# Start-up and tail rework: first input block loaded in two halves, constants built on GpSimd, activation table warmed early, last output copy shared between ScalarE and VectorE

A Trainium2 kernel in raw Bass, reviewed for correctness before it was run.

## The reference

~~~python
import numpy as np
import jax
import jax.numpy as jnp
def _softmax(x, axis=-1):
    return jax.nn.softmax(x, axis=axis)
def _gelu(x):
    return jax.nn.gelu(x, approximate=True)
def _silu(x):
    return jax.nn.silu(x)
def _sigmoid(x):
    return jax.nn.sigmoid(x)
def _layernorm(x, axis=-1, eps=1e-05):
    m = jnp.mean(x, axis=axis, keepdims=True)
    v = jnp.var(x, axis=axis, keepdims=True)
    return (x - m) / jnp.sqrt(v + eps)
def _scatter_add(tgt, idx, src, axis=0):
    return tgt.at[idx].add(src)
def _segment_sum(src, seg, n):
    return jax.ops.segment_sum(src, seg, n)
kernel_name = 'mk_prb_d2_jaxref_r8_cd10b5'
def setup_inputs(seed: int=0):
    np.random.seed(seed)
    _w = jnp.asarray
    def _L0_attn_setup():
        import jax, jax.numpy as jnp
        import numpy as np
        EPS = 1e-15
        HEAD_DIM = 32
        PAD_VAL = 1.0
        key = jax.random.key(seed)
        k1, k2, k3, k4 = jax.random.split(key, 4)
        B, N, C = (2, 512, 256)
        s = 1.0 / np.sqrt(C).astype(np.float32)
        x = jax.random.normal(k1, (B, N, C), jnp.float32)
        w_qkv = jax.random.normal(k2, (3 * C, C), jnp.float32) * s
        w_proj = jax.random.normal(k3, (C, C), jnp.float32) * s
        b_proj = jax.random.normal(k4, (C,), jnp.float32) * 0.01
        return {'x': x, 'w_qkv': w_qkv, 'w_proj': w_proj, 'b_proj': b_proj}
    _L0_attn_in = _L0_attn_setup()
    def _L0_ffn_setup():
        import jax, jax.numpy as jnp
        import numpy as np
        B, S, D = (2, 256, 256)
        MOE_D = 176
        E = 16
        K = 6
        ALPHA = 0.001
        def _moe_forward(x, gate_w, w_gate, w_up, w_down):
            b, s, d = x.shape
            T = b * s
            h = x.reshape(T, d)
            logits = h @ gate_w.T
            scores = jax.nn.softmax(logits.astype(jnp.float32), axis=-1)
            topk_w, topk_idx = jax.lax.top_k(scores, K)
            cw = jnp.zeros((T, E), jnp.float32)
            cw = cw.at[jnp.arange(T)[:, None], topk_idx].add(topk_w)
            y = jnp.zeros((T, d), x.dtype)
            for e in range(E):
                g = h @ w_gate[e].T
                u = h @ w_up[e].T
                out = jax.nn.silu(g) * u @ w_down[e].T
                y = y + cw[:, e:e + 1].astype(x.dtype) * out
            counts = jnp.sum(jax.nn.one_hot(topk_idx.reshape(b, s * K), E, dtype=jnp.float32), axis=1)
            ce = counts * (E / (s * K))
            scores_bse = scores.reshape(b, s, E)
            aux = jnp.mean(jnp.sum(ce * scores_bse.mean(axis=1), axis=1)) * ALPHA
            return (y.reshape(b, s, d), aux)
        key = jax.random.key(seed)
        ks = jax.random.split(key, 5)
        sd = 1.0 / np.sqrt(D)
        sm = 1.0 / np.sqrt(MOE_D)
        return {'x': jax.random.normal(ks[0], (B, S, D), jnp.float32), 'gate_w': jax.random.normal(ks[1], (E, D), jnp.float32) * sd, 'w_gate': jax.random.normal(ks[2], (E, MOE_D, D), jnp.float32) * sd, 'w_up': jax.random.normal(ks[3], (E, MOE_D, D), jnp.float32) * sd, 'w_down': jax.random.normal(ks[4], (E, D, MOE_D), jnp.float32) * sm}
    _L0_ffn_in = _L0_ffn_setup()
    def _L1_attn_setup():
        import jax, jax.numpy as jnp
        import numpy as np
        DIM = 256
        HIDDEN = 512
        BATCH = 4
        SEQ = 256
        key = jax.random.key(seed)
        ks = jax.random.split(key, 4)
        scale_in = 1.0 / np.sqrt(DIM)
        scale_out = 1.0 / np.sqrt(HIDDEN)
        return {'x': jax.random.normal(ks[0], (BATCH, SEQ, DIM), dtype=jnp.float32), 'W_in': jax.random.normal(ks[1], (HIDDEN, DIM), dtype=jnp.float32) * scale_in, 'b_in': jnp.zeros((HIDDEN,), dtype=jnp.float32), 'W_out': jax.random.normal(ks[2], (DIM, HIDDEN), dtype=jnp.float32) * scale_out, 'b_out': jnp.zeros((DIM,), dtype=jnp.float32), 'gamma': jnp.ones((HIDDEN,), dtype=jnp.float32), 'beta': jnp.zeros((HIDDEN,), dtype=jnp.float32)}
    _L1_attn_in = _L1_attn_setup()
    def _L1_ffn_setup():
        import jax, jax.numpy as jnp
        import numpy as np
        B, S, H = (2, 128, 256)
        E, K, F = (8, 2, 176)
        N_SHARED = 2
        FS = F * N_SHARED
        ROUTED_SCALE = 1.0
        def _swiglu_mlp(x, wg, wu, wd):
            return jax.nn.silu(x @ wg.T) * (x @ wu.T) @ wd.T
        key = jax.random.key(seed)
        ks = jax.random.split(key, 8)
        def w(k, shape, fan_in):
            return jax.random.normal(k, shape, jnp.float32) * (1.0 / np.sqrt(fan_in))
        return {'hidden_states': jax.random.normal(ks[0], (B, S, H), jnp.float32), 'gate_weight': w(ks[1], (E, H), H), 'w_gate': w(ks[2], (E, F, H), H), 'w_up': w(ks[3], (E, F, H), H), 'w_down': w(ks[4], (E, H, F), F), 'sw_gate': w(ks[5], (FS, H), H), 'sw_up': w(ks[6], (FS, H), H), 'sw_down': w(ks[7], (H, FS), FS)}
    _L1_ffn_in = _L1_ffn_setup()
    _d = {'L0_attn_x': _L0_attn_in['x'], 'L0_attn_w_qkv': _L0_attn_in['w_qkv'], 'L0_attn_w_proj': _L0_attn_in['w_proj'], 'L0_attn_b_proj': _L0_attn_in['b_proj'], 'L0_ffn_gate_w': _L0_ffn_in['gate_w'], 'L0_ffn_w_gate': _L0_ffn_in['w_gate'], 'L0_ffn_w_up': _L0_ffn_in['w_up'], 'L0_ffn_w_down': _L0_ffn_in['w_down'], 'L1_attn_W_in': _L1_attn_in['W_in'], 'L1_attn_b_in': _L1_attn_in['b_in'], 'L1_attn_W_out': _L1_attn_in['W_out'], 'L1_attn_b_out': _L1_attn_in['b_out'], 'L1_attn_gamma': _L1_attn_in['gamma'], 'L1_attn_beta': _L1_attn_in['beta'], 'L1_ffn_gate_weight': _L1_ffn_in['gate_weight'], 'L1_ffn_w_gate': _L1_ffn_in['w_gate'], 'L1_ffn_w_up': _L1_ffn_in['w_up'], 'L1_ffn_w_down': _L1_ffn_in['w_down'], 'L1_ffn_sw_gate': _L1_ffn_in['sw_gate'], 'L1_ffn_sw_up': _L1_ffn_in['sw_up'], 'L1_ffn_sw_down': _L1_ffn_in['sw_down']}
    _x0 = _d['L0_attn_x']
    _d['L0_attn_x'] = jax.random.normal(jax.random.fold_in(jax.random.key(seed), 1), (4, 512, 256), dtype=_x0.dtype)
    del _x0
    return _d
def reference(L0_attn_x, L0_attn_w_qkv, L0_attn_w_proj, L0_attn_b_proj, L0_ffn_gate_w, L0_ffn_w_gate, L0_ffn_w_up, L0_ffn_w_down, L1_attn_W_in, L1_attn_b_in, L1_attn_W_out, L1_attn_b_out, L1_attn_gamma, L1_attn_beta, L1_ffn_gate_weight, L1_ffn_w_gate, L1_ffn_w_up, L1_ffn_w_down, L1_ffn_sw_gate, L1_ffn_sw_up, L1_ffn_sw_down):
    def _L0_attn_ref(x, w_qkv, w_proj, b_proj):
        import jax, jax.numpy as jnp
        import numpy as np
        EPS = 1e-15
        HEAD_DIM = 32
        PAD_VAL = 1.0
        B, N, C = x.shape
        d = HEAD_DIM
        h = C // d
        qkv = (x @ w_qkv.T).reshape(B, N, 3, C)
        q, k, v = (qkv[:, :, 0], qkv[:, :, 1], qkv[:, :, 2])
        def to_heads(t):
            return t.reshape(B, N, h, d).transpose(0, 2, 3, 1)
        q = jax.nn.relu(to_heads(q))
        k = jax.nn.relu(to_heads(k))
        v = to_heads(v)
        v_pad = jnp.pad(v, ((0, 0), (0, 0), (0, 1), (0, 0)), constant_values=PAD_VAL)
        vk = jnp.einsum('bhen,bhdn->bhed', v_pad, k)
        out = jnp.einsum('bhed,bhdn->bhen', vk, q)
        out = out[:, :, :-1] / (out[:, :, -1:] + EPS)
        out = out.reshape(B, C, N).transpose(0, 2, 1)
        return out @ w_proj.T + b_proj
    def _L0_ffn_ref(x, gate_w, w_gate, w_up, w_down):
        import jax, jax.numpy as jnp
        import numpy as np
        B, S, D = (2, 256, 256)
        MOE_D = 176
        E = 16
        K = 6
        ALPHA = 0.001
        def _moe_forward(x, gate_w, w_gate, w_up, w_down):
            b, s, d = x.shape
            T = b * s
            h = x.reshape(T, d)
            logits = h @ gate_w.T
            scores = jax.nn.softmax(logits.astype(jnp.float32), axis=-1)
            topk_w, topk_idx = jax.lax.top_k(scores, K)
            cw = jnp.zeros((T, E), jnp.float32)
            cw = cw.at[jnp.arange(T)[:, None], topk_idx].add(topk_w)
            y = jnp.zeros((T, d), x.dtype)
            for e in range(E):
                g = h @ w_gate[e].T
                u = h @ w_up[e].T
                out = jax.nn.silu(g) * u @ w_down[e].T
                y = y + cw[:, e:e + 1].astype(x.dtype) * out
            counts = jnp.sum(jax.nn.one_hot(topk_idx.reshape(b, s * K), E, dtype=jnp.float32), axis=1)
            ce = counts * (E / (s * K))
            scores_bse = scores.reshape(b, s, E)
            aux = jnp.mean(jnp.sum(ce * scores_bse.mean(axis=1), axis=1)) * ALPHA
            return (y.reshape(b, s, d), aux)
        y, _aux = _moe_forward(x, gate_w, w_gate, w_up, w_down)
        return y
    def _L1_attn_ref(x, W_in, b_in, W_out, b_out, gamma, beta):
        import jax, jax.numpy as jnp
        import numpy as np
        DIM = 256
        HIDDEN = 512
        BATCH = 4
        SEQ = 256
        u = jnp.einsum('bsd,hd->bsh', x, W_in) + b_in
        def step(state, u_t):
            s = jnp.tanh(u_t + state * gamma + beta)
            return (s, s)
        init = jnp.zeros((x.shape[0], W_in.shape[0]), dtype=x.dtype)
        _, states = jax.lax.scan(step, init, jnp.swapaxes(u, 0, 1))
        states = jnp.swapaxes(states, 0, 1)
        y = jnp.einsum('bsh,dh->bsd', states, W_out) + b_out
        return y
    def _L1_ffn_ref(hidden_states, gate_weight, w_gate, w_up, w_down, sw_gate, sw_up, sw_down):
        import jax, jax.numpy as jnp
        import numpy as np
        B, S, H = (2, 128, 256)
        E, K, F = (8, 2, 176)
        N_SHARED = 2
        FS = F * N_SHARED
        ROUTED_SCALE = 1.0
        def _swiglu_mlp(x, wg, wu, wd):
            return jax.nn.silu(x @ wg.T) * (x @ wu.T) @ wd.T
        b, s, h = hidden_states.shape
        x = hidden_states.reshape(-1, h)
        T = x.shape[0]
        logits = x.astype(jnp.float32) @ gate_weight.astype(jnp.float32).T
        scores = jax.nn.softmax(logits, axis=-1)
        topk_w, topk_idx = jax.lax.top_k(scores, K)
        topk_w = topk_w / (jnp.sum(topk_w, axis=-1, keepdims=True) + 1e-20)
        topk_w = topk_w * ROUTED_SCALE
        cw = jnp.zeros((T, E), jnp.float32).at[jnp.arange(T)[:, None], topk_idx].add(topk_w)
        g = jax.nn.silu(jnp.einsum('th,efh->tef', x, w_gate)) * jnp.einsum('th,efh->tef', x, w_up)
        expert_out = jnp.einsum('tef,ehf->teh', g, w_down)
        y = jnp.einsum('te,teh->th', cw, expert_out).reshape(b, s, h)
        y = y + _swiglu_mlp(x, sw_gate, sw_up, sw_down).reshape(b, s, h)
        return y
    x = L0_attn_x
    xn = _layernorm(x, axis=-1)
    x = x + _L0_attn_ref(xn, L0_attn_w_qkv, L0_attn_w_proj, L0_attn_b_proj) + _L0_ffn_ref(xn, L0_ffn_gate_w, L0_ffn_w_gate, L0_ffn_w_up, L0_ffn_w_down)
    xn = _layernorm(x, axis=-1)
    x = x + _L1_attn_ref(xn, L1_attn_W_in, L1_attn_b_in, L1_attn_W_out, L1_attn_b_out, L1_attn_gamma, L1_attn_beta) + _L1_ffn_ref(xn, L1_ffn_gate_weight, L1_ffn_w_gate, L1_ffn_w_up, L1_ffn_w_down, L1_ffn_sw_gate, L1_ffn_sw_up, L1_ffn_sw_down)
    return x
_drawn_inputs = setup_inputs
def setup_inputs(seed=0):
    import zlib
    import numpy as np
    out = dict(_drawn_inputs(seed))
    spreads = {'L1_attn_b_in': (0.0, 0.1),
     'L1_attn_b_out': (0.0, 0.1),
     'L1_attn_gamma': (1.0, 0.2),
     'L1_attn_beta': (0.0, 0.1)}
    factors = {'L0_attn_b_proj': 2.816}
    for name, (base, spread) in spreads.items():
        noise = np.random.default_rng([zlib.crc32(name.encode()), seed]).standard_normal(out[name].shape)
        drawn = base * np.exp(spread * noise) if base else spread * noise
        out[name] = jnp.asarray(drawn.astype(out[name].dtype))
    for name, factor in factors.items():
        out[name] = (out[name] * factor).astype(out[name].dtype)
    return out
~~~

## The kernel before

This version passed the check below.

Parts that the change does not touch are left out, as marked.

~~~python
import concourse.bass as bass
from concourse import mybir
from contextlib import ExitStack
P = 128
BATCH, SEQ, DIM = 4, 512, 256
KD = DIM // P
BLOCKS = SEQ // P
TILES = BLOCKS * BATCH
COLS = BATCH * P
HEAD = 32
EPS_ATTN = 1e-15
EPS_NORM = 1e-5
EPS_TOPK = 1e-20
FE = 176
E0, K0 = 16, 6
E1, K1, SHARED = 8, 2, 2
CH0 = E0 * FE // P
CH1 = -(-(E1 + SHARED) * FE // P)
CHUNKS = (CH0, CH1)
UNITS0, UNITS1 = FE // CH0, FE // (CH1 - 1)
UNITS_LAST = FE - (CH1 - 1) * UNITS1
UNITS_SHARED = P - E1 * UNITS1
SHARED_LAST = SHARED * FE - (CH1 - 1) * UNITS_SHARED
assert UNITS0 * CH0 == FE and E1 * UNITS_LAST + SHARED_LAST <= min(P, E0 * UNITS_LAST) and E0 * UNITS1 >= P
HIDDEN = 512
KH = HIDDEN // P
LANES = KH * BATCH
W_SCALE = 64.0
H_SCALE = 64.0
Y_DESCALE = 1.0 / (W_SCALE * H_SCALE)
PIECE = 768
QKV, MISC, CHUNK0, REC = 0, 2, 3, 3 + CH0
SLOTS = REC + 3
EARLY = 8
WARM_UP = 26
STEPS = 10
HALF = STEPS // 2
TICKS = -(-SEQ // STEPS)
SLOTS_T = TICKS * STEPS
SPLIT_AT = (0, 32, 64)
def build(nc, x, weights, consts, vectors, out):
    f32, f16, bf16, i32 = mybir.dt.float32, mybir.dt.float16, mybir.dt.bfloat16, mybir.dt.int32
    ALU, ACT, AX = mybir.AluOpType, mybir.ActivationFunctionType, mybir.AxisListType
    DS = bass.ds
    ctx = ExitStack()
    with ctx:
        def sb(name, shape, dt=f32):
            return ctx.enter_context(nc.sbuf_tensor(name, shape, dt))
        def sem(name):
            return ctx.enter_context(nc.semaphore(name))
        W = sb("W", [P, SLOTS, 2, PIECE], f16)
# ... lines 52 to 54 left out
        US = sb("US", [P, LANES, SLOTS_T + 8])
# ... lines 56 to 62 left out
        hl = sb("hl", [P, 2, COLS], f16)
        BD = sb("BD", [P, BATCH, 2, P])
        KS = sb("KS", [P, BATCH, 2, P // HEAD])
        rden = sb("rden", [P, BATCH * DIM // HEAD])
        zeros = sb("zeros", [P, COLS], bf16)
        sel = sb("sel", [P, 3, P], bf16)
        CS = sb("CS", [P, 3, COLS])
        cwT = sb("cwT", [P, 2, BLOCKS, COLS], bf16)
        cst = sb("cst", [P, 2 * P])
        identb = sb("identb", [P, P], bf16)
        vec = sb("vec", [P, 3 * KH + 2 * KD])
        ubias = sb("ubias", [P, KH])
        stats = sb("stats", [P, BATCH, 6])
        mv = sb("mv", [P, BATCH, 2])
        rstd = sb("rstd", [P, BATCH])
        var = sb("var", [P, BATCH])
        half_var = sb("half_var", [P, BATCH])
        guess = sb("guess", [P, BATCH], i32)
        gmax = sb("gmax", [P, BATCH])
        gsum = sb("gsum", [P, 2, BATCH])
        gexp = sb("gexp", [P, BLOCKS, BATCH, E0])
        gprob = sb("gprob", [P, BATCH, E0 + 8])
        grest = sb("grest", [P, BATCH, E0 + 8])
        gtop = sb("gtop", [P, BATCH, 8])
        cw3 = sb("cw3", [P, BATCH, P], bf16)
        ident, mask = cst[:, 0:P], cst[:, P:2 * P]
        def scratch(n, dt=f32):
            return scr[:, n:n + 2, :].rearrange("p a n -> p (a n)").bitcast(dt)
# ... lines 91 to 103 left out
        def bank(name):
            return ctx.enter_context(nc.psum_tensor(name, [P, 512], f32))
        G = bank("G")
        U = [bank("U0"), bank("U1")]
        C = bank("C")
        Y = [[bank("Y00"), bank("Y01")], [bank("Y10"), bank("Y11")]]
        SUM = P + 1
        IN_G = 2 * BATCH - 6
        kvsum = [(Y[0] + [G])[g // 3][:, (g % 3) * SUM:(g % 3 + 1) * SUM] for g in range(2 * BATCH)]
        x_loaded = [sem(f"x_loaded{j}") for j in range(BLOCKS)]
        consts_loaded = sem("consts_loaded")
        early_loaded = [sem(f"early_loaded{s}") for s in range(EARLY)]
        stage_loaded = [sem("stage_loaded0"), sem("stage_loaded1")]
        heads_split = sem("heads_split")
        pieces_split = sem("pieces_split")
        early_scaled = sem("early_scaled")
        sel_made = sem("sel_made")
        zeros_made = sem("zeros_made")
        ones_made = sem("ones_made")
        dve_order = sem("dve_order")
        pool_order = sem("pool_order")
        xn_done = sem("xn_done")
        xn_turned = sem("xn_turned")
        xhead_done = sem("xhead_done")
        xtail_done = sem("xtail_done")
        logits_done = sem("logits_done")
        shifted_done = sem("shifted_done")
        exp_done = sem("exp_done")
        cw_done = sem("cw_done")
        cw_turned = sem("cw_turned")
        cwT_done = sem("cwT_done")
        kv_done = sem("kv_done")
# ... lines 136 to 155 left out
        htail_done = sem("htail_done")
        down_done = sem("down_done")
        y_copied = sem("y_copied")
        y_turned = sem("y_turned")
        x_added = sem("x_added")
        u_done = sem("u_done")
        u_copied = sem("u_copied")
        u_in_ring = sem("u_in_ring")
        z_done = sem("z_done")
        state_done = sem("state_done")
        state_scaled_done = sem("state_scaled_done")
        state_head = sem("state_head")
        states_out = sem("states_out")
        out_stored = sem("out_stored")
        PHASES = [(0, j) for j in range(BLOCKS)] + [(1, j) for j in range(BLOCKS)]
        PAIRS = (CH0 // 2, CH1 // 2)
        FIRST_TICK = 7
        def chunks_before(layer, j):
            return j * CH0 if layer == 0 else BLOCKS * CH0 + j * CH1
        def tick_of(layer, j, k):
            pairs = (j * PAIRS[0] if layer == 0 else BLOCKS * PAIRS[0] + j * PAIRS[1]) + k
            return pairs - PAIRS[0] - FIRST_TICK
        def has_tick(layer, j, k):
            return 0 <= tick_of(layer, j, k) < TICKS
        def loads(layer, j, k):
            late = PAIRS[0] - 1
            if (layer, j) == (0, 0) and k < (SLOTS - EARLY) // 2:
                return 2, EARLY, 0
            if (layer, j) == (0, BLOCKS - 1) and k >= 1:
                return 1, SLOTS, 1
            if (layer, j) == (1, 0) and k < CH1 - late:
                return 1, SLOTS + late, 0
            return None
        SUM_COPY, SUM_TURN, NORM, NORM_TURN, INPUT_A, INPUT_B = 1, 2, 2, 4, 5, 6
        LOGITS, ROUTE, CW_TURN = 5, 6, 8
        LATE_CW_TURN = 4
        QUERY, DENOM, NUMER = 7, 8, 9
        O_TURN, PROJECT = 0, 2
        FIRST_DENOM, FIRST_NUMER, FIRST_O_TURN, FIRST_PROJECT = 1, 2, 3, 4
        EARLY_ROUTE = (2, 4, 6)
        SPREAD = (9, 5)
        SPREAD_LAST = 3
        STATES = 6
# ... lines 199 to 273 left out
        def slot_of(piece):
            return piece - SLOTS + CHUNK0 if isinstance(piece, int) and piece >= SLOTS else piece
        def spreads(phase, last):
            return phase + 1 + max(0, phase - BLOCKS) + last
        def turned_before(phase, last):
            if phase > BLOCKS + 1:
                return 2 * BLOCKS
            return min(2 * BLOCKS - 1, BLOCKS + phase - 1) if phase else 1
        def spread_before(r):
            if r == 2 * BLOCKS - 1:
                return spreads(BLOCKS + 1, True)
            return max(0, r - BLOCKS + 2) if r >= BLOCKS else min(r, 1)
        def spread_slot(phase, last):
            return CS[:, 2 if last else phase % 2, :]
        def states_ready(t):
            return 2 * (t // STEPS) + (1 if t % STEPS < HALF else 2)
        def head_cols(b, h):
            return slice((b * 2 + h) * (P // HEAD), (b * 2 + h + 1) * (P // HEAD))
        block = ctx.enter_context(nc.Block())
        @block.sync
        def _(sp):
            def load_x(j):
                sp.dma_start(xres[:, j, :, :], x[:, P * j:P * j + P, :].rearrange("b t d -> t b d"))\
                  .then_inc(x_loaded[j], 16)
            def load_early(s):
                sp.dma_start(early[:, s * PIECE:(s + 1) * PIECE], weights[s, :, :]).then_inc(early_loaded[s], 16)
            load_x(0)
            sp.dma_start(cst[:, :], consts).then_inc(consts_loaded, 16)
            sp.dma_start(vec[:, :], vectors).then_inc(consts_loaded, 16)
            for s in reversed(range(CHUNK0)):
                load_early(s)
            load_x(1)
            load_x(2)
            load_x(3)
            for s in range(CHUNK0, EARLY):
                load_early(s)
            for a in range(2):
                sp.dma_start(stage[:, a, :], weights[EARLY + a, :, :]).then_inc(stage_loaded[a], 16)
            with sp.Fori(EARLY // 2 + 1, (SLOTS + CH1) // 2) as r:
                for a in range(2):
                    sp.wait_ge(pieces_split, 2 * r + a - 1)
                    sp.dma_start(stage[:, a, :], weights[DS(2 * r + a, 1), :, :].rearrange("o p n -> (o p) n"))\
                      .then_inc(stage_loaded[a], 16)
            for j in range(BLOCKS):
                for half in range(2):
                    sp.wait_ge(x_added, 2 * (BLOCKS + j) + half + 1)
                    sp.dma_start(out[2 * half:2 * half + 2, P * j:P * j + P, :].rearrange("b t d -> t b d"),
                                 xres[:, j, 2 * half:2 * half + 2, :]).then_inc(out_stored, 16)
            sp.wait_ge(out_stored, 16 * 2 * BLOCKS)
        @block.tensor
        def _(pe):
            def weight(slot, part, off):
                return W[:, DS(slot, 1), part, off:off + P].rearrange("p o n -> p (o n)")
            PRODUCTS = ((0, 0), (0, 1), (1, 0))
# ... lines 328 to 335 left out
            def norm_turn(i, pair):
# ... lines 337 to 340 left out
                last.then_inc(xn_turned, 1)
            def logits(r, bank_):
                j, experts = r % BLOCKS, (E0, E1)[r // BLOCKS]
                off = 2 * DIM + (r // BLOCKS) * KD * E0
                pe.wait_ge(xtail_done, KD * (r + 1))
                for b in range(BATCH):
                    n = 0
                    for kd in range(KD):
                        for xp in range(2):
                            for wp in range(2):
                                last = nc.tensor.matmul(
                                    bank_[:, b * experts:(b + 1) * experts], xT[:, j, kd, xp, b * P:(b + 1) * P],
                                    W[:, MISC, wp, off + kd * experts:off + (kd + 1) * experts],
                                    start=n == 0, stop=n == 4 * KD - 1)
                                n += 1
                last.then_inc(logits_done, 1)
            def cw_turn(r, bank_):
                pe.wait_ge(cw_done, r + 1)
                pe.wait_ge(shifted_done, BLOCKS)
                after(pe, cwT_done, r)
                after(pe, spread_copied, spread_before(r))
                for b in range(BATCH):
                    last = nc.tensor.transpose(bank_[:, :].bitcast(bf16)[:, b * P:(b + 1) * P], cw3[:, b, :], identb[:, :])
                last.then_inc(cw_turned, 1)
            def query(j, pair):
                if j == 0:
                    pe.wait_ge(xtail_done, KD * BLOCKS)
                elif j > 1:
                    pe.wait_ge(u_copied, KH * (j - 1))
                    pe.wait_ge(shifted_done, BLOCKS + j - 1)
                for h in range(2):
# ... lines 372 to 404 left out
            def states(j, pair):
                pe.wait_ge(states_out, states_ready(P * (j + 1)))
                for dh in range(KD):
                    def w_out(c, dh=dh):
                        slot, off = (REC + c, HIDDEN) if c < 2 else (REC + 2, (c - 2) * DIM)
                        return lambda p_: W[:, slot, p_, off + dh * P:off + (dh + 1) * P]
# ... lines 411 to 413 left out
            def sum_turn(phase, pair):
                pe.wait_ge(y_copied, KD * (phase + 1))
                for half in range(2):
                    for b in range(2):
# ... lines 418 to 422 left out
            def inputs(j, c0, pair):
                pe.wait_ge(xtail_done, KD * (BLOCKS + j + 1))
                if c0:
                    pe.wait_ge(u_copied, KH * j + c0)
                if j == 0:
                    pe.wait_ge(pieces_split, SLOTS)
# ... lines 429 to 464 left out
            for _ in range(WARM_UP):
                nc.tensor.matmul(U[0][:, :], zeros[:, 0:P], zeros[:, :], start=True, stop=True)
            pe.wait_ge(consts_loaded, 32)
            norm_turn(0, Y[1])
            pe.wait_ge(pieces_split, CHUNK0)
# ... lines 470 to 483 left out
            query(0, Y[1])
            pe.wait_ge(sel_made, 2 * 3 * len(SPLIT_AT))
            spread(0, False)
            def gate_up(layer, j, c, a):
# ... lines 488 to 502 left out
                product(U[a], KD * P).then_inc(up_done, 1)
            def down(phase, c, a, start=False, stop=False):
                layer, j = PHASES[phase]
                pe.wait_ge(htail_done, chunks_before(layer, j) + c + 1)
                act = (hh, hl)
                for dh in range(KD):
                    last = split_product(Y[phase % 2][dh][:, :], [
                        (lambda p_: weight(CHUNK0 + c, p_, 2 * KD * P + dh * P), lambda p_: act[p_][:, a, :])],
                        start=start, stop=stop)
                last.then_inc(down_done, 1)
            def last_down(phase, a):
                down(phase, CHUNKS[PHASES[phase][0]] - 2 + a, a, stop=a == 1)
# ... lines 515 to 529 left out
        def _(act):
            def split_head(slot, src):
                nc.scalar.activation(W[:, DS(slot, 1), 0, :].rearrange("p o n -> p (o n)"), src, ACT.Copy,
                                     scale=W_SCALE).then_inc(heads_split, 1)
            def split_early(s):
                act.wait_ge(early_loaded[s], 16)
                split_head(s, early[:, s * PIECE:(s + 1) * PIECE])
            def split_staged(piece, a):
                act.wait_ge(stage_loaded[a], 8 * (piece - EARLY - a) + 16)
                if isinstance(piece, int) and piece >= SLOTS:
                    act.wait_ge(down_done, (BLOCKS - 1) * CH0 + piece - SLOTS + 1)
                split_head(slot_of(piece), stage[:, a, :])
            def norm_turn(i, pair):
                act.wait_ge(xn_turned, i + 1)
                for kd in range(KD):
                    nc.scalar.activation(xT[:, i % BLOCKS, kd, 0, :], pair[kd][:, :], ACT.Copy).then_inc(xhead_done, 1)
            def logits(r, bank_):
                act.wait_ge(shifted_done, r + 1)
                g = gexp[:, r % BLOCKS, :, 0:(E0, E1)[r // BLOCKS]]
                nc.scalar.activation(g, g, ACT.Exp, scale=1.0 / W_SCALE).then_inc(exp_done, 1)
            def cw_turn(r, bank_):
                act.wait_ge(cw_turned, r + 1)
                nc.scalar.activation(cwT[:, r // BLOCKS, r % BLOCKS, :], bank_[:, :].bitcast(bf16)[:, 0:COLS], ACT.Copy)\
                  .then_inc(cwT_done, 1)
            def query(j, pair):
                for h in range(2):
                    act.wait_ge(q_done, 2 * j + h + 1)
                    nc.scalar.activation(qT[h], pair[h][:, :], ACT.Relu, scale=1.0 / W_SCALE).then_inc(q_copied, 1)
            def o_turn(j, pair):
                for h in range(2):
                    act.wait_ge(o_turned, 2 * j + h + 1)
                    nc.scalar.activation(oT[:, h, 0, :], pair[h][:, :], ACT.Copy, scale=H_SCALE).then_inc(ohead_done, 1)
            def sum_copy(phase, pair):
                layer, j = PHASES[phase]
                act.wait_ge(down_done, chunks_before(layer, j) + CHUNKS[layer])
                for dh in range(KD):
                    bias = vec[:, 3 * KH + layer * KD + dh:3 * KH + layer * KD + dh + 1]
                    nc.scalar.activation(yT[dh], pair[dh][:, :], ACT.Identity, bias=bias, scale=Y_DESCALE)\
                      .then_inc(y_copied, 1)
            def inputs(j, c0, pair):
                for c in range(c0, c0 + 2):
                    act.wait_ge(u_done, KH * j + c + 1)
                    nc.scalar.activation(US[:, BATCH * c:BATCH * (c + 1), P * j:P * (j + 1)],
                                         pair[c - c0][:, :].rearrange("p (b t) -> p b t", b=BATCH), ACT.Identity,
                                         bias=ubias[:, c:c + 1], scale=1.0 / W_SCALE).then_inc(u_copied, 1)
            def first_tick():
                nc.scalar.activation(ring[:, 0, 0::2], gam[:, 0::2], ACT.Copy).then_inc(state_done, 1)
            def spread(phase, last):
                act.wait_ge(spread_done, spreads(phase, last))
                used = phase if last else phase - 1
                if used > 0:
                    act.wait_ge(h_done, chunks_before(*PHASES[used]))
                nc.scalar.activation(spread_slot(phase, last), C[:, :], ACT.Copy).then_inc(spread_copied, 1)
            share = {"spread": spread, "norm_turn": norm_turn, "logits": logits, "cw_turn": cw_turn, "query": query, "o_turn": o_turn,
                     "sum_copy": sum_copy, "inputs": inputs, "first_tick": first_tick}
            for s in reversed(range(CHUNK0)):
                split_early(s)
            norm_turn(0, Y[1])
            act.wait_ge(ones_made, 1)
            for j in range(BLOCKS):
                for b in range(BATCH):
                    if b == (2 if j else 3) and j + 1 < BLOCKS:
                        norm_turn(j + 1, Y[1])
                    act.wait_ge(kv_done, BATCH * j + b + 1)
                    nc.scalar.activation(kr[b % 2], U[b % 2][:, 0:DIM], ACT.Relu, scale=1.0 / W_SCALE)
                    nc.scalar.activation(vx[b % 2][:, :, 0:P], U[b % 2][:, DIM:2 * DIM].rearrange("p (h e) -> p h e", h=2),
                                         ACT.Copy, scale=1.0 / W_SCALE).then_inc(kv_copied, 1)
                if j:
                    logits(j - 1, C)
                split_early(CHUNK0 + j)
            cw_turn(0, C)
            query(0, Y[1])
            logits(BLOCKS - 1, C)
            spread(0, False)
            for s in range(CHUNK0 + BLOCKS, EARLY):
                split_early(s)
            def silu(n, a):
                act.wait_ge(gate_done, n + 1)
                after(act, gated_done, n - 1)
                nc.scalar.activation(sg[a], G[:, :], ACT.Silu, scale=1.0 / W_SCALE).then_inc(silu_done, 1)
            def h_head(n, a):
                act.wait_ge(h_done, n + 1)
                nc.scalar.activation(hh[:, a, :], h32[a], ACT.Copy).then_inc(hhead_done, 1)
            def step(tick, i):
                if tick is None:
# ... lines 615 to 617 left out
                if i == STEPS - 1:
                    act.wait_ge(states_out, 2 * tick + 1)
                act.wait_ge(z_done, STEPS * tick + i + 1)
                nc.scalar.activation(ring[:, (i + 1) % STEPS, 0::2], zbuf[:, 1::2], ACT.Tanh).then_inc(state_done, 1)
            for phase, (layer, j) in enumerate(PHASES):
# ... lines 623 to 635 left out
            n = chunks_before(*PHASES[-1]) + CHUNKS[1]
            act.wait_ge(down_done, n - 2)
            h_head(n - 1, 1)
            sum_copy(len(PHASES) - 1, Y[(len(PHASES) - 1) % 2])
        @block.vector
        def _(dve):
            ordered = [0]
            def mark(ins):
                ordered[0] += 1
                return ins.then_inc(dve_order, 1)
            def settle():
                dve.wait_ge(dve_order, ordered[0])
            def norm(j, part, weaving=True):
                if part in (0, 4, 5, 6, 7, 8, 9, 10, 11):
                    settle()
# ... lines 651 to 670 left out
                elif part < 11 + BATCH:
                    b = part - 11
                    if weaving and b == 0:
                        dve.wait_ge(down_done, chunks_before(*PHASES[j + 1]) + 3)
                    nc.vector.tensor_scalar(xn[:, b, :], xres[:, j, b, :], mv[:, b, 0:1], rstd[:, b:b + 1],
                                            ALU.subtract, ALU.mult).then_inc(xn_done, 1)
            def norm_turn(i, pair):
                for kd in range(KD):
                    dve.wait_ge(xhead_done, KD * i + kd + 1)
                    nc.vector.tensor_tensor(xT[:, i % BLOCKS, kd, 1, :], pair[kd][:, :], xT[:, i % BLOCKS, kd, 0, :],
                                            ALU.subtract).then_inc(xtail_done, 1)
            def split_tail(slot, count, src):
                dve.wait_ge(heads_split, count + 1)
                dst = W[:, DS(slot, 1), :, :].rearrange("p o h n -> p (o h) n")
                nc.vector.scalar_tensor_tensor(out=dst[:, 1, :], in0=src, scalar=W_SCALE, in1=dst[:, 0, :],
                                               op0=ALU.mult, op1=ALU.subtract).then_inc(pieces_split, 1)
            def logits(r, bank_):
                E = (E0, E1)[r // BLOCKS]
                lg = bank_[:, 0:BATCH * E].rearrange("p (b e) -> p b e", e=E)
                dve.wait_ge(logits_done, r + 1)
                settle()
                if r:
                    dve.wait_ge(shifted_done, r)
                mark(nc.vector.tensor_reduce(gmax[:, :], lg, AX.X, ALU.max))
                settle()
                nc.vector.tensor_tensor(gexp[:, r % BLOCKS, :, 0:E], lg, gmax[:, :].unsqueeze(2).broadcast_to([P, BATCH, E]),
                                        ALU.subtract).then_inc(shifted_done, 1)
            def route(r, part):
                layer = r // BLOCKS
                E, K = ((E0, K0), (E1, K1))[layer]
# ... lines 701 to 714 left out
                if part == 0:
                    dve.wait_ge(exp_done, r + 1)
                    if r:
                        dve.wait_ge(cw_done, r)
                    if r in (0, BLOCKS):
                        mark(nc.vector.memset(gprob[:, :, E:E + rest], -1.0))
# ... lines 721 to 734 left out
                elif part == 5:
                    mark(nc.vector.tensor_tensor(cw, p, cw, ALU.subtract))
                    if r:
                        dve.wait_ge(cw_turned, r)
                    if r in (0, BLOCKS):
                        mark(nc.vector.memset(cw3[:, :, :], 0.0))
# ... lines 741 to 756 left out
            def denom(j, pair):
                dve.wait_ge(den_done, j + 1)
                settle()
                if j:
                    dve.wait_ge(o_done, 2 * j)
                mark(nc.vector.tensor_scalar(rden[:, :], pair[0][:, 0:BATCH * DIM // HEAD], EPS_ATTN, None, ALU.add))
                settle()
                nc.vector.reciprocal(rden[:, :], rden[:, :]).then_inc(rden_done, 1)
            def numer(j, pair):
                dve.wait_ge(rden_done, j + 1)
                heads = 2 * DIM // HEAD
                for half in range(2):
                    dve.wait_ge(num_done, 2 * j + half + 1)
                    nc.vector.tensor_tensor(
                        otok[:, 2 * half:2 * half + 2, :].rearrange("p b (h e) -> p (b h) e", e=HEAD),
                        pair[half][:, :].rearrange("p (h e) -> p h e", e=HEAD),
                        rden[:, half * heads:(half + 1) * heads].unsqueeze(2).broadcast_to([P, heads, HEAD]),
                        ALU.mult).then_inc(o_done, 1)
            def o_turn(j, pair):
                for h in range(2):
                    dve.wait_ge(ohead_done, 2 * j + h + 1)
                    nc.vector.scalar_tensor_tensor(out=oT[:, h, 1, :], in0=pair[h][:, :], scalar=H_SCALE, in1=oT[:, h, 0, :],
                                                   op0=ALU.mult, op1=ALU.subtract).then_inc(otail_done, 1)
            def sum_turn(phase, pair):
                j = PHASES[phase][1]
                for half in range(2):
                    dve.wait_ge(y_turned, 2 * phase + half + 1)
                    nc.vector.tensor_tensor(xres[:, j, 2 * half:2 * half + 2, :], xres[:, j, 2 * half:2 * half + 2, :],
                                            pair[half][:, :].rearrange("p (b d) -> p b d", b=2), ALU.add)\
                      .then_inc(x_added, 1)
                if phase < BLOCKS:
                    dve.wait_ge(x_added, 2 * (phase + 1))
            share = {"logits": logits, "route": route, "denom": denom, "numer": numer, "o_turn": o_turn,
                     "sum_turn": sum_turn, "norm": norm, "norm_turn": norm_turn}
            def block_stats(j):
                dve.wait_ge(x_loaded[j], 16)
                for part in range(BATCH):
                    norm(j, part, False)
            mark(nc.vector.memset(gam[:, :], 0.0))
            for n in range(2):
                mark(nc.vector.memset(vx[n][:, :, P:SUM], 1.0))
            block_stats(0)
            dve.wait_ge(consts_loaded, 32)
            for b in range(BATCH):
                mark(nc.vector.tensor_copy(gam[:, :].rearrange("p (c b two) -> p c b two", b=BATCH, two=2)[:, :, b, 1],
                                           vec[:, 0:KH]))
            mark(nc.vector.tensor_tensor(ubias[:, :], vec[:, KH:2 * KH], vec[:, 2 * KH:3 * KH], ALU.add))
            settle()
            nc.vector.tensor_copy(identb[:, :], ident).then_inc(ones_made, 1)
            for j in range(BLOCKS):
                for part in range(BATCH, 11 + BATCH):
                    if part == 11:
                        after(dve, xn_turned, j)
                    norm(j, part, False)
                if j == 0:
                    for s in reversed(range(MISC)):
                        split_tail(s, MISC - s, early[:, s * PIECE:(s + 1) * PIECE])
                    norm_turn(0, Y[1])
                    block_stats(1)
                else:
                    if j + 1 < BLOCKS:
                        block_stats(j + 1)
                    logits(j - 1, C)
                    norm_turn(j, Y[1])
            for part in range(STEPS):
                route(0, part)
            logits(BLOCKS - 1, C)
            dve.wait_ge(kvsum_done, 1)
            for g in reversed(range(2 * BATCH)):
                b, h, kv = g // 2, g % 2, kvsum[g]
                nc.vector.tensor_tensor(BD[:, b, h, :], mask, kv[:, 0:P], ALU.mult).then_inc(kvsum_masked, 1)
                nc.vector.tensor_tensor(KS[:, b, h, :], mask[:, ::HEAD], kv[:, P:SUM].broadcast_to([P, P // HEAD]),
                                        ALU.mult).then_inc(kvsum_masked, 1)
            dve.wait_ge(pieces_split, EARLY)
            mark(nc.vector.memset(US[:, :, SEQ:SLOTS_T + 8], 0.0))
            def step(tick, i):
                if tick is None:
                    return
                if i % HALF == 0:
                    dve.wait_ge(u_in_ring, 2 * tick + i // HALF + 1)
                dve.wait_ge(state_done, STEPS * tick + i + 1)
                nc.vector.tensor_tensor_scan(zbuf[:, :], gam[:, :], ring[:, i, :], 0.0, ALU.mult, ALU.add)\
                  .then_inc(z_done, 1)
            def gated(n, a):
                dve.wait_ge(silu_done, n + 1)
                dve.wait_ge(up_done, n + 1)
                after(dve, htail_done, n - 1)
                nc.vector.tensor_tensor(h32[a], sg[a], U[a][:, :], ALU.mult).then_inc(gated_done, 1)
            def routed(phase, last, n, a):
                dve.wait_ge(gated_done, n + 1)
                dve.wait_ge(spread_copied, spreads(phase, last))
                nc.vector.tensor_tensor(h32[a], h32[a], spread_slot(phase, last), ALU.mult).then_inc(h_done, 1)
            for phase, (layer, j) in enumerate(PHASES):
                def pair(k, tick, pieces, woven):
# ... lines 851 to 855 left out
                    for a in range(2):
                        step_and(HALF * a)
                        if a or not isinstance(k, int) or k:
                            routed(phase, False, n + a - 1, 1 - a)
                        elif phase:
                            routed(phase - 1, phase > BLOCKS, n - 1, 1)
                        for i in range(1, HALF - 1):
                            step_and(HALF * a + i)
                        gated(n + a, a)
                        step_and(HALF * a + HALF - 1)
                    for a, piece in enumerate(pieces):
                        split_tail(slot_of(piece), piece, stage[:, piece % 2 if len(pieces) == 1 else a, :])
                run_phase(dve, phase, pair, share)
            routed(len(PHASES) - 1, True, chunks_before(*PHASES[-1]) + CHUNKS[1] - 1, 1)
            sum_turn(len(PHASES) - 1, Y[(len(PHASES) - 1) % 2])
        @block.gpsimd
        def _(pool):
            nc.gpsimd.memset(zeros[:, :], 0.0).then_inc(zeros_made, 1)
            def split_tail(s, heads, n):
                scaled = early[:, s * PIECE:(s + 1) * PIECE]
                pool.wait_ge(heads_split, heads + 1)
                nc.gpsimd.tensor_scalar(scaled, scaled, W_SCALE, None, ALU.mult).then_inc(early_scaled, 1)
                pool.wait_ge(early_scaled, n + 1)
                if n == 1:
                    pool.wait_ge(pieces_split, CHUNK0)
                nc.gpsimd.tensor_tensor(W[:, s, 1, :], scaled, W[:, s, 0, :], ALU.subtract).then_inc(pieces_split, 1)
            split_tail(MISC, 0, 0)
            nc.gpsimd.memset(h_scale[:, :, :], H_SCALE).then_inc(pool_order, 1)
            nc.gpsimd.memset(sel[:, :, :], 0.0).then_inc(pool_order, 1)
            pool.wait_ge(pool_order, 2)
            for r, at in enumerate(SPLIT_AT):
                nc.gpsimd.memset(sel[at:at + E0, :, :], 1.0).then_inc(pool_order, 1)
                pool.wait_ge(pool_order, 3 + r)
                for n, units in enumerate((UNITS0, UNITS1, UNITS_LAST)):
                    rows = sel[at:at + E0, n, :]
                    done = 2 * (3 * r + n)
                    after(pool, sel_made, done)
                    nc.gpsimd.affine_select(out=rows, in_=rows, compare_op=ALU.is_ge, fill=0.0, base=0,
                                            pattern=[[1, P]], channel_multiplier=-units).then_inc(sel_made, 1)
                    pool.wait_ge(sel_made, done + 1)
                    nc.gpsimd.affine_select(out=rows, in_=rows, compare_op=ALU.is_ge, fill=0.0, base=units - 1,
                                            pattern=[[-1, P]], channel_multiplier=units).then_inc(sel_made, 1)
            pool.wait_ge(sel_made, 2 * 3 * len(SPLIT_AT))
            for n, s in enumerate(range(CHUNK0, EARLY)):
                split_tail(s, s, n + 1)
            def h_tail(n, a):
                pool.wait_ge(hhead_done, n + 1)
                nc.gpsimd.tensor_tensor(hl[:, a, :], h32[a], hh[:, a, :], ALU.subtract).then_inc(htail_done, 1)
            def rows_of(half, which):
                return ring[:, half * HALF:(half + 1) * HALF, which::2].rearrange("p r l -> p l r")
            def take_u(tick, half):
                nc.gpsimd.tensor_copy(rows_of(half, 1), US[:, :, DS(STEPS * tick + half * HALF, HALF)]).then_inc(u_in_ring, 1)
            def keep_states(tick, half):
                span = US16[:, :, DS(STEPS * tick + half * HALF, HALF), :]
                kept = state_scaled[:, half, :, :]
                nc.gpsimd.tensor_tensor(kept, rows_of(half, 0), h_scale[:, :, :], ALU.mult).then_inc(state_scaled_done, 1)
                pool.wait_ge(state_scaled_done, 2 * tick + half + 1)
                nc.gpsimd.tensor_copy(span[:, :, :, 0], kept).then_inc(state_head, 1)
                pool.wait_ge(state_head, 2 * tick + half + 1)
                nc.gpsimd.tensor_tensor(span[:, :, :, 1], kept, span[:, :, :, 0], ALU.subtract)\
                  .then_inc(states_out, 1)
            def first_tick():
                pool.wait_ge(u_copied, KH)
                take_u(0, 0)
            def more_inputs(blocks):
                pool.wait_ge(u_copied, KH * blocks)
            share = {"first_tick": first_tick, "more_inputs": more_inputs}
            for phase, (layer, j) in enumerate(PHASES):
                def pair(k, tick, pieces, woven):
                    n = chunks_before(layer, j) + 2 * k
                    if tick is not None:
                        pool.wait_ge(state_done, STEPS * tick + 1)
                        if not isinstance(tick, int) or tick:
                            keep_states(tick - 1, 1)
# ... lines 930 to 932 left out
                    if tick is not None:
                        pool.wait_ge(state_done, STEPS * tick + HALF + 1)
                        keep_states(tick, 0)
                        take_u(tick + 1, 0)
# ... lines 937 to 939 left out
def kernel(**inputs):
# ... lines 941 to 998 left out
    aps = [nc.dram_tensor(n, v.shape, f32, kind="ExternalInput").ap() for n, v in arrays.items()]
    out = nc.dram_tensor("out", x.shape, f32, kind="ExternalOutput").ap()
# ... lines 1001 to 1004 left out
~~~

## The change

The change shortens the head and the tail of the kernel. The first block of `x` arrives in two DMAs, so that VectorE can begin statistics on batches 0 and 1 while batches 2 and 3 are still loading. Building `gam`, `ubias` and `identb` moves from VectorE to GpSimd under a new semaphore `consts_made`, and a one-column Silu on ScalarE brings in its table before the main phases. At the end, ScalarE copies one half of the last sum and VectorE the other.

~~~diff
--- before.py
+++ after.py
@@ -71,8 +71,9 @@
         cst = sb("cst", [P, 2 * P])
         identb = sb("identb", [P, P], bf16)
         vec = sb("vec", [P, 3 * KH + 2 * KD])
         ubias = sb("ubias", [P, KH])
+        unused = sb("unused", [P, 1])
         stats = sb("stats", [P, BATCH, 6])
         mv = sb("mv", [P, BATCH, 2])
         rstd = sb("rstd", [P, BATCH])
         var = sb("var", [P, BATCH])
@@ -119,8 +120,9 @@
         early_scaled = sem("early_scaled")
         sel_made = sem("sel_made")
         zeros_made = sem("zeros_made")
         ones_made = sem("ones_made")
+        consts_made = sem("consts_made")
         dve_order = sem("dve_order")
         pool_order = sem("pool_order")
         xn_done = sem("xn_done")
         xn_turned = sem("xn_turned")
@@ -166,8 +168,9 @@
         state_scaled_done = sem("state_scaled_done")
         state_head = sem("state_head")
         states_out = sem("states_out")
         out_stored = sem("out_stored")
+        CONSTS_MADE = BATCH + 3
         PHASES = [(0, j) for j in range(BLOCKS)] + [(1, j) for j in range(BLOCKS)]
         PAIRS = (CH0 // 2, CH1 // 2)
         FIRST_TICK = 7
         def chunks_before(layer, j):
@@ -282,8 +285,11 @@
         def spread_before(r):
             if r == 2 * BLOCKS - 1:
                 return spreads(BLOCKS + 1, True)
             return max(0, r - BLOCKS + 2) if r >= BLOCKS else min(r, 1)
+        def out_bias(layer, dh):
+            at = 3 * KH + layer * KD + dh
+            return vec[:, at:at + 1]
         def spread_slot(phase, last):
             return CS[:, 2 if last else phase % 2, :]
         def states_ready(t):
             return 2 * (t // STEPS) + (1 if t % STEPS < HALF else 2)
@@ -296,9 +302,11 @@
                 sp.dma_start(xres[:, j, :, :], x[:, P * j:P * j + P, :].rearrange("b t d -> t b d"))\
                   .then_inc(x_loaded[j], 16)
             def load_early(s):
                 sp.dma_start(early[:, s * PIECE:(s + 1) * PIECE], weights[s, :, :]).then_inc(early_loaded[s], 16)
-            load_x(0)
+            for half in range(2):
+                pair = slice(2 * half, 2 * half + 2)
+                sp.dma_start(xres[:, 0, pair, :], x[pair, 0:P, :].rearrange("b t d -> t b d")).then_inc(x_loaded[0], 16)
             sp.dma_start(cst[:, :], consts).then_inc(consts_loaded, 16)
             sp.dma_start(vec[:, :], vectors).then_inc(consts_loaded, 16)
             for s in reversed(range(CHUNK0)):
                 load_early(s)
@@ -355,8 +363,10 @@
                                 n += 1
                 last.then_inc(logits_done, 1)
             def cw_turn(r, bank_):
                 pe.wait_ge(cw_done, r + 1)
+                if r == 0:
+                    pe.wait_ge(consts_made, CONSTS_MADE)
                 pe.wait_ge(shifted_done, BLOCKS)
                 after(pe, cwT_done, r)
                 after(pe, spread_copied, spread_before(r))
                 for b in range(BATCH):
@@ -561,11 +571,10 @@
                     nc.scalar.activation(oT[:, h, 0, :], pair[h][:, :], ACT.Copy, scale=H_SCALE).then_inc(ohead_done, 1)
             def sum_copy(phase, pair):
                 layer, j = PHASES[phase]
                 act.wait_ge(down_done, chunks_before(layer, j) + CHUNKS[layer])
-                for dh in range(KD):
-                    bias = vec[:, 3 * KH + layer * KD + dh:3 * KH + layer * KD + dh + 1]
-                    nc.scalar.activation(yT[dh], pair[dh][:, :], ACT.Identity, bias=bias, scale=Y_DESCALE)\
+                for dh in range(KD if phase + 1 < len(PHASES) else 1):
+                    nc.scalar.activation(yT[dh], pair[dh][:, :], ACT.Identity, bias=out_bias(layer, dh), scale=Y_DESCALE)\
                       .then_inc(y_copied, 1)
             def inputs(j, c0, pair):
                 for c in range(c0, c0 + 2):
                     act.wait_ge(u_done, KH * j + c + 1)
@@ -584,9 +593,9 @@
                      "sum_copy": sum_copy, "inputs": inputs, "first_tick": first_tick}
             for s in reversed(range(CHUNK0)):
                 split_early(s)
             norm_turn(0, Y[1])
-            act.wait_ge(ones_made, 1)
+            act.wait_ge(ones_made, 2)
             for j in range(BLOCKS):
                 for b in range(BATCH):
                     if b == (2 if j else 3) and j + 1 < BLOCKS:
                         norm_turn(j + 1, Y[1])
@@ -596,11 +605,13 @@
                                          ACT.Copy, scale=1.0 / W_SCALE).then_inc(kv_copied, 1)
                 if j:
                     logits(j - 1, C)
                 split_early(CHUNK0 + j)
+            logits(BLOCKS - 1, C)
+            act.wait_ge(consts_made, CONSTS_MADE)
+            nc.scalar.activation(unused[:, :], ubias[:, 0:1], ACT.Silu)
             cw_turn(0, C)
             query(0, Y[1])
-            logits(BLOCKS - 1, C)
             spread(0, False)
             for s in range(CHUNK0 + BLOCKS, EARLY):
                 split_early(s)
             def silu(n, a):
@@ -788,22 +799,14 @@
                     dve.wait_ge(x_added, 2 * (phase + 1))
             share = {"logits": logits, "route": route, "denom": denom, "numer": numer, "o_turn": o_turn,
                      "sum_turn": sum_turn, "norm": norm, "norm_turn": norm_turn}
             def block_stats(j):
-                dve.wait_ge(x_loaded[j], 16)
-                for part in range(BATCH):
-                    norm(j, part, False)
-            mark(nc.vector.memset(gam[:, :], 0.0))
+                for b in range(BATCH):
+                    dve.wait_ge(x_loaded[j], 32 if j == 0 and b >= 2 else 16)
+                    norm(j, b, False)
             for n in range(2):
-                mark(nc.vector.memset(vx[n][:, :, P:SUM], 1.0))
+                nc.vector.memset(vx[n][:, :, P:SUM], 1.0).then_inc(ones_made, 1)
             block_stats(0)
-            dve.wait_ge(consts_loaded, 32)
-            for b in range(BATCH):
-                mark(nc.vector.tensor_copy(gam[:, :].rearrange("p (c b two) -> p c b two", b=BATCH, two=2)[:, :, b, 1],
-                                           vec[:, 0:KH]))
-            mark(nc.vector.tensor_tensor(ubias[:, :], vec[:, KH:2 * KH], vec[:, 2 * KH:3 * KH], ALU.add))
-            settle()
-            nc.vector.tensor_copy(identb[:, :], ident).then_inc(ones_made, 1)
             for j in range(BLOCKS):
                 for part in range(BATCH, 11 + BATCH):
                     if part == 11:
                         after(dve, xn_turned, j)
@@ -866,8 +869,11 @@
                     for a, piece in enumerate(pieces):
                         split_tail(slot_of(piece), piece, stage[:, piece % 2 if len(pieces) == 1 else a, :])
                 run_phase(dve, phase, pair, share)
             routed(len(PHASES) - 1, True, chunks_before(*PHASES[-1]) + CHUNKS[1] - 1, 1)
+            dve.wait_ge(down_done, chunks_before(*PHASES[-1]) + CHUNKS[1])
+            nc.vector.tensor_scalar(yT[1], Y[(len(PHASES) - 1) % 2][1][:, :], Y_DESCALE, out_bias(1, 1), ALU.mult, ALU.add)\
+              .then_inc(y_copied, 1)
             sum_turn(len(PHASES) - 1, Y[(len(PHASES) - 1) % 2])
         @block.gpsimd
         def _(pool):
             nc.gpsimd.memset(zeros[:, :], 0.0).then_inc(zeros_made, 1)
@@ -879,8 +885,16 @@
                 if n == 1:
                     pool.wait_ge(pieces_split, CHUNK0)
                 nc.gpsimd.tensor_tensor(W[:, s, 1, :], scaled, W[:, s, 0, :], ALU.subtract).then_inc(pieces_split, 1)
             split_tail(MISC, 0, 0)
+            nc.gpsimd.memset(gam[:, :], 0.0).then_inc(consts_made, 1)
+            pool.wait_ge(consts_loaded, 32)
+            pool.wait_ge(consts_made, 1)
+            for b in range(BATCH):
+                nc.gpsimd.tensor_copy(gam[:, :].rearrange("p (c b two) -> p c b two", b=BATCH, two=2)[:, :, b, 1],
+                                      vec[:, 0:KH]).then_inc(consts_made, 1)
+            nc.gpsimd.tensor_tensor(ubias[:, :], vec[:, KH:2 * KH], vec[:, 2 * KH:3 * KH], ALU.add).then_inc(consts_made, 1)
+            nc.gpsimd.tensor_copy(identb[:, :], ident).then_inc(consts_made, 1)
             nc.gpsimd.memset(h_scale[:, :, :], H_SCALE).then_inc(pool_order, 1)
             nc.gpsimd.memset(sel[:, :, :], 0.0).then_inc(pool_order, 1)
             pool.wait_ge(pool_order, 2)
             for r, at in enumerate(SPLIT_AT):
~~~

## The check

The check is the build for the chip, then a run in the instruction-level simulator with its race detector on. The run must end, and the outputs must be finite and agree with the reference within bounds. The ways it can end:

A. it passes
B. a data race: two accesses to the same memory (SBUF, PSUM or DRAM) that nothing orders, a PSUM bank conflict among them
C. a semaphore race: a wait that different increments can meet, or an increment or clear that is not ordered with a wait and can change what the wait sees
D. deadlock or hang: instructions wait on each other for ever, whether the build finds the cycle, the simulator stops, or the run times out
E. NaN or inf turns up in an output or on the way
F. wrong values: finite, but they differ from the reference by more than the check allows
G. a read of memory that was never written or still holds another tile's data, or an access out of bounds
H. the build refuses the kernel: no space, an operand or instruction that the hardware rules do not allow, or a check of the builder such as low-precision accumulation
I. the chip stops the program with an error

## The review, before the run

**`x_loaded[0]` (least trust).** The single load becomes two `dma_start`s, issued back to back with no wait between them. Both carry `.then_inc(x_loaded[0], 16)`.
- `block_stats(0)` runs `dve.wait_ge(x_loaded[j], 32 if j == 0 and b >= 2 else 16)`. Batches 0 and 1 go ahead at 16, batches 2 and 3 at 32.
- The 32 is sound, because it needs every increment. The 16 is not: the semaphore can hold 32 in all, and nothing says which 16 arrive first.
- Each DMA may contribute 8. Then VectorE would read `xres[:, 0, 0, :]` before the first DMA has landed.
- Issue order on SP does not help. The Trainium skill, page "DMA: Bandwidth & Descriptors", says that completion is not FIFO per issuing engine. It also says that two DMAs in flight on one semaphore can satisfy a wait meant for the first.
- The rest of the kernel respects this. `early_loaded` has one semaphore per piece. `stage_loaded[a]` has one transfer in flight, because SP first waits on `pieces_split`. `consts_loaded` and `out_stored` are waited on only at their full totals.
- This is a wait that different increments can meet. In timing order the values would probably come out right, so the race detector is what should object.

**`consts_made`.** The increments are 1 (memset), 4 (copies), 1 (`ubias`) and 1 (`identb`), which is 7 = `BATCH + 3`. Pool's own wait for 1 separates the memset from the copies that overwrite it, and only the memset has been issued by then. `consts_loaded` at 32 covers `vec` and `ident`.

**Readers of the constants.**
- PE reads `identb` in `cw_turn` after `consts_made` at 7.
- ScalarE waits for 7 before it reads `ubias` in the Silu and in `inputs`, and before it reads `gam` in `first_tick`.
- VectorE's scan reads `gam` after `state_done`, which ScalarE raises after that wait.
- VectorE lost its own `consts_loaded` wait, but it reads `mask` only after `kvsum_done`. PE raises that after `pe.wait_ge(consts_loaded, 32)`.

**`ones_made`.** Two `vx` memsets increment it and ScalarE waits for 2. PE's reads of `vx` follow `kv_copied`, so they are ordered. The dropped `mark` calls lower `ordered[0]` and the real count together, so `settle()` still matches.

**Moved `logits(BLOCKS - 1, C)` on ScalarE.** It waits for `shifted_done` at 4. VectorE raises that after `route(0, ...)`, which needs only the earlier `exp_done`. PE's `cw_turn(0)` already waited for `shifted_done` at 4, so no new cycle appears. The exponential works on `gexp`, not on bank C.

**GpSimd progress.** Before the constants, Pool needs only the head of `MISC`, which is ScalarE's first split. The constants need only input DMAs. No deadlock was found.

**Last copy.**
- ScalarE increments `y_copied` once and VectorE once. The total is 14 + 2 = 16, and PE waits for `KD * 8 = 16`, so both are required.
- The earlier wait for 14 cannot be met by VectorE's increment, since that follows the final `down_done`, after PE's previous `sum_turn`.
- The same `down_done` wait orders the write of `yT[1]` after PE's earlier reads of it.
- ScalarE reads `Y[1][0]` and VectorE `Y[1][1]`, which are separate banks. PE overwrites them only after 16.

**Shapes and numerics.** `out_bias(1, 1)` is column 15 of 16. The `gam` copies are `[P, 4]` to `[P, 4]`. Multiply then add equals the old scale and bias. `unused` is written and never read. The two slices of `x` and `xres` match.

Every suspicion closes except the wait for 16. The remaining doubt is whether the detector treats same-queue DMAs as ordered, or names the unordered read instead of the semaphore.

Chances: A 17%, B 12%, C 64%, D 2%, E 1%, F 1%, G 1%, H 2%, I 0%.

Forecast: C

## The result

The version failed with a semaphore race.

~~~text
SemaphoreRace: DVE (I-7730) waits for semaphore $100 x_loaded0 >= 16, which can be met by SP (I-52) (incremented it to 16) and also by SP (I-53) (incremented it to 32): on hardware the wait may pass after either.
~~~

## The repair

A later version passed the same check. Against the failing version:

~~~diff
--- before.py
+++ after.py
@@ -106,18 +106,19 @@
             return ctx.enter_context(nc.psum_tensor(name, [P, 512], f32))
         G = bank("G")
         U = [bank("U0"), bank("U1")]
         C = bank("C")
         Y = [[bank("Y00"), bank("Y01")], [bank("Y10"), bank("Y11")]]
         SUM = P + 1
         IN_G = 2 * BATCH - 6
         kvsum = [(Y[0] + [G])[g // 3][:, (g % 3) * SUM:(g % 3 + 1) * SUM] for g in range(2 * BATCH)]
         x_loaded = [sem(f"x_loaded{j}") for j in range(BLOCKS)]
+        x0_rest_loaded = sem("x0_rest_loaded")
         consts_loaded = sem("consts_loaded")
         early_loaded = [sem(f"early_loaded{s}") for s in range(EARLY)]
         stage_loaded = [sem("stage_loaded0"), sem("stage_loaded1")]
         heads_split = sem("heads_split")
         pieces_split = sem("pieces_split")
         early_scaled = sem("early_scaled")
         sel_made = sem("sel_made")
         zeros_made = sem("zeros_made")
         ones_made = sem("ones_made")
@@ -299,19 +300,20 @@
         @block.sync
         def _(sp):
             def load_x(j):
                 sp.dma_start(xres[:, j, :, :], x[:, P * j:P * j + P, :].rearrange("b t d -> t b d"))\
                   .then_inc(x_loaded[j], 16)
             def load_early(s):
                 sp.dma_start(early[:, s * PIECE:(s + 1) * PIECE], weights[s, :, :]).then_inc(early_loaded[s], 16)
             for half in range(2):
                 pair = slice(2 * half, 2 * half + 2)
-                sp.dma_start(xres[:, 0, pair, :], x[pair, 0:P, :].rearrange("b t d -> t b d")).then_inc(x_loaded[0], 16)
+                sp.dma_start(xres[:, 0, pair, :], x[pair, 0:P, :].rearrange("b t d -> t b d"))\
+                  .then_inc((x_loaded[0], x0_rest_loaded)[half], 16)
             sp.dma_start(cst[:, :], consts).then_inc(consts_loaded, 16)
             sp.dma_start(vec[:, :], vectors).then_inc(consts_loaded, 16)
             for s in reversed(range(CHUNK0)):
                 load_early(s)
             load_x(1)
             load_x(2)
             load_x(3)
             for s in range(CHUNK0, EARLY):
                 load_early(s)
@@ -794,20 +796,22 @@
                     dve.wait_ge(y_turned, 2 * phase + half + 1)
                     nc.vector.tensor_tensor(xres[:, j, 2 * half:2 * half + 2, :], xres[:, j, 2 * half:2 * half + 2, :],
                                             pair[half][:, :].rearrange("p (b d) -> p b d", b=2), ALU.add)\
                       .then_inc(x_added, 1)
                 if phase < BLOCKS:
                     dve.wait_ge(x_added, 2 * (phase + 1))
             share = {"logits": logits, "route": route, "denom": denom, "numer": numer, "o_turn": o_turn,
                      "sum_turn": sum_turn, "norm": norm, "norm_turn": norm_turn}
             def block_stats(j):
+                dve.wait_ge(x_loaded[j], 16)
                 for b in range(BATCH):
-                    dve.wait_ge(x_loaded[j], 32 if j == 0 and b >= 2 else 16)
+                    if (j, b) == (0, 2):
+                        dve.wait_ge(x0_rest_loaded, 16)
                     norm(j, b, False)
             for n in range(2):
                 nc.vector.memset(vx[n][:, :, P:SUM], 1.0).then_inc(ones_made, 1)
             block_stats(0)
             for j in range(BLOCKS):
                 for part in range(BATCH, 11 + BATCH):
                     if part == 11:
                         after(dve, xn_turned, j)
                     norm(j, part, False)
~~~

## Which parts matter

Each of these was run through the same check:

- only the part of the repair at lines 115 to 115 (from `consts_loaded = sem("consts_loaded")`) of the failing version: failed with a semaphore race, as before
- the repair without its part at lines 308 to 308 (from `sp.dma_start(xres[:, 0, pair, :], x[pair, 0:P, :].rearrange("b t d -> `) of the failing version: failed with a semaphore race, as before
- the repair without its part at lines 803 to 804 (from `for b in range(BATCH):`) of the failing version: deadlocked ("DeadlockException: Deadlock detected! / simulate(): machine quiescent with 36 timeline(s) still parked — deadlock: /   core 0 I-10664: parked on SemWait { wait: SyncWait { sync_type: semaphore, id: 116, ant_name: Some("heads_split"), wait_mode: sem_ge_imm, wait_value: Some(4), wait_reg: None }, receive_overhead_ns: 35 }")

## Why

**The fault.** SP issues two DMAs for block 0 in `for half in range(2):`, with no wait between them. Each one ends in `.then_inc(x_loaded[0], 16)`, so `x_loaded[0]` climbs from 0 to 32 in total.

VectorE then runs `dve.wait_ge(x_loaded[j], 32 if j == 0 and b >= 2 else 16)`. For batches 0 and 1 the wait is for 16, half of the total. It is meant to say that the first DMA has landed, but it only says that 16 of the 32 increments have arrived.

A DMA's engines finish independently, so either DMA can be the one that carries the semaphore past 16. The tool lists both as candidates: I-52, which took it to 16, and I-53, which took it to 32. Both are SP instructions, and the only increments of `x_loaded[0]` in the code are those two DMAs. The simulated order, 16 and then 32, is what the author's threshold relies on, and the tool says that hardware does not guarantee it.

Before the change, a single `load_x(0)` raised the semaphore to 16, so 16 was the total and only one increment could meet it. Splitting the load without splitting the semaphore turned the same number into a partial count.

**The repair.** Three parts work together:
- `x0_rest_loaded = sem("x0_rest_loaded")` declares a second semaphore.
- `.then_inc((x_loaded[0], x0_rest_loaded)[half], 16)` gives each DMA its own semaphore, so 16 is again the total on each.
- `dve.wait_ge(x0_rest_loaded, 16)` at `(j, b) == (0, 2)` replaces the wait for 32.

This is a cure. Batches 0 and 1 now wait for the whole of the first DMA, and batches 2 and 3 for the second as well. The early start of the statistics is kept.

**What the part runs decide.** The declaration alone fails as before, since nothing uses it. Leaving out the SP part also fails as before: both DMAs still raise `x_loaded[0]`, and VectorE still waits for 16 on it. So the separation at the increments removes the race.

Leaving out the VectorE part deadlocks. `x_loaded[0]` now stops at 16, and `block_stats(0)` still asks for 32 at `b` = 2.
- VectorE is held in `block_stats(0)`, ahead of the normalised output for block 0.
- On ScalarE, `norm_turn(0, Y[1])` stands before `split_early(CHUNK0 + j)`, which would raise `heads_split` to 4 (three `split_early` calls come before it). `norm_turn` waits for `xn_turned`, a PE result.
- On GpSimd, `split_tail(s, s, n + 1)` with `s` = 3 waits for `heads_split` >= 4.

The parked instruction printed, `heads_split` with value 4, fits that GpSimd wait. It is a far end of the chain, not its cause. Part of PE's `norm_turn` is left out above, so the link from `xn_done` to `xn_turned` is inferred from the names and the order.

Moving `dve.wait_ge(x_loaded[j], 16)` out of the batch loop only drops repeated waits; keeping it inside should be equally safe (not run). The moved constants, the early Silu and the shared last copy have nothing to do with the failure, and the repair leaves them as they are.

**Not settled.** No run shows the failing version's wait for 32 judged on its own. Waiting for 32 before every batch of block 0 would ask for every increment and give up the overlap; that is not run.

## On a chip

Yes, it could do harm: the Trainium skill, page "DMA: Bandwidth & Descriptors", says that a DMA's engines add to its semaphore as they finish and that two DMAs in flight on one semaphore can meet a wait early, with stale partitions observed on trn2. Here VectorE could take the statistics of batches 0 and 1 from `xres` before all of their rows had landed, giving wrong values without an error. No chip run of this kernel is shown.

## The review in hindsight

The review was right, and it named both the place and the letter. The deciding step was to treat 16 as a share of a total and not as the mark of one DMA: "The 32 is sound, because it needs every increment. The 16 is not: the semaphore can hold 32 in all, and nothing says which 16 arrive first."

It then closed the obvious escape, that SP issues the halves in order, by noting that completion is not FIFO per issuing engine. It also compared the wait with the kernel's other DMA semaphores, where a wait asks for the full total or only one transfer is in flight. That comparison made 16 stand out.

It left open whether the detector treats same-queue DMAs as ordered, or names the unordered read first. The run answers both for these two DMAs: the detector does not treat their increments as ordered, and it named the semaphore. The other areas it passed as safe are carried unchanged into the version that passes.

## What to carry to other kernels

When one DMA is split into several, look again at every wait on its semaphore: a threshold that used to be the total becomes a partial count that any of the pieces can meet. Give each transfer in flight its own semaphore, or wait only for the sum of every transfer that can have been issued on it by then; issue order on one queue does not order completions. When increments move to a new semaphore, recheck every wait in the same edit, because a wait left at the old total, which is no longer reached, parks its engine, and the deadlock report may print a wait far from it.
